# A change to a kernel

A Trainium2 kernel in raw Bass. Each change is traced through the code before it is run; then its result is given, and at the end why.

## The inputs

From the reference program:

~~~python
kernel_name = 'mk_xattn_ffn_d1_seqx_r8_ae4e09'
~~~

The reference program's inputs, by name, type and shape:

~~~text
x: float32 [8, 128, 128]
ctx_1024: float32 [8, 128, 128]
L0_xattn_wq: float32 [128, 128]
L0_xattn_bq: float32 [128]
L0_xattn_wk: float32 [128, 128]
L0_xattn_bk: float32 [128]
L0_xattn_wv: float32 [128, 128]
L0_xattn_bv: float32 [128]
L0_xattn_wo: float32 [128, 128]
L0_xattn_bo: float32 [128]
L0_ffn_norm_scale: float32 [128]
L0_ffn_gate_w: float32 [32, 128]
L0_ffn_gate_b: float32 [32]
L0_ffn_w1: float32 [32, 256, 128]
L0_ffn_b1: float32 [32, 256]
L0_ffn_w2: float32 [32, 128, 128]
L0_ffn_b2: float32 [32, 128]
~~~

## The kernel

This version passes the check below. Parts that the changes do not touch are left out, as marked.

~~~python
from contextlib import ExitStack
import numpy as np
import concourse.bass as bass
from concourse import mybir
F32 = mybir.dt.float32
BF16 = mybir.dt.bfloat16
I32 = mybir.dt.int32
U32 = mybir.dt.uint32
ALU = mybir.AluOpType
ACT = mybir.ActivationFunctionType
AX = mybir.AxisListType
P = 128
B = 8
D = 128
H = 16
DK = D // H
G = 4
HP = H // 2
E = 32
K = 4
FF = 128
TOK = B * P
TILES = 64
PAIRS = TILES // 2
U = 4
ROW = D + 4
LIMIT = 7.0
ALPHA = 1.702
EPS = 1e-5
C_ID, C_TRI, C_IOTA, C_BASE, C_CODE, C_P, C_DUMMY, C_STEP = 0, 128, 256, 288, 320, 352, 353, 417
C_PAIR = C_STEP + B
C_END = C_PAIR + 1
NB = 3 * D
# ... lines 34 to 47 left out
def build(nc, x, ctxT, wqT, wkvT, small_b, woT, bo, scale, gateT, gate_b, w1T, w2T, b12, consts, out):
    ctx = ExitStack()
    def sb(name, shape, dt=F32):
        return ctx.enter_context(nc.sbuf_tensor(name, shape, dt))
    def sem(name):
        return ctx.enter_context(nc.semaphore(name))
    with ctx:
        routed = nc.dram_tensor("routed", (E * TOK, ROW), F32, kind="Internal").ap()
        returned = nc.dram_tensor("returned", (K * TOK + TILES * P, D), F32, kind="Internal").ap()
        bias_d = nc.dram_tensor("bias_parts", (3, P * 96), BF16, kind="Internal").ap()
# ... lines 58 to 66 left out
        sc_sb = sb("sc_sb", [P, D])
        gate_sb = sb("gate_sb", [P, E])
        gb_sb = sb("gb_sb", [P, E])
        g_sb = sb("g_sb", [P, E])
# ... lines 71 to 81 left out
        tri_bf = sb("tri_bf", [P, P], BF16)
        id_bf = sb("id_bf", [P, P], BF16)
        sel = sb("sel", [P, HP, P], BF16)
        ones_bf = sb("ones_bf", [P, P], BF16)
# ... lines 86 to 120 left out
        rows = sb("rows", [P, 2, K, ROW])
        tT = sb("tT", [P, P])
        top = sb("top", [P, 8])
        topi = sb("topi", [P, 8], U32)
# ... lines 125 to 130 left out
        m_bf = sb("m_bf", [P, E], BF16)
        m_sum = sb("m_sum", [P, E], BF16)
# ... lines 133 to 168 left out
        scores = [ctx.enter_context(nc.psum_tensor(f"scores{i}", [P, 1024], F32)) for i in range(2)]
        bank = [scores[0][:, 0:512], scores[0][:, 512:1024], scores[1][:, 0:512], scores[1][:, 512:1024]]
        bank += [ctx.enter_context(nc.psum_tensor(f"bank{i}", [P, 512], F32))[:, :] for i in range(4, 8)]
        turned = [bank[4].bitcast(BF16), bank[5].bitcast(BF16)]
        m_turned = bank[7][:, 0:P // 2].bitcast(BF16)
        g_ps = bank[4][:, 0:E]
        rank_ps = bank[4][:, E:2 * E]
        cst_ld = sem("cst_ld")
# ... lines 177 to 201 left out
        p1_done = sem("p1_done")
        v_done = sem("v_done")
        r1_done = sem("r1_done")
        p2_done = sem("p2_done")
        kpart_done = sem("kpart_done")
        qpart_done = sem("qpart_done")
        k_mm = sem("k_mm")
        q_mm = sem("q_mm")
        k_done = sem("k_done")
        q_done = sem("q_done")
        x_ld = [sem("x_ld0"), sem("x_ld1")]
# ... lines 213 to 215 left out
        st_mm = [sem("st_mm0"), sem("st_mm1")]
        exp_done = [sem("exp_done0"), sem("exp_done1")]
        max_done = sem("max_done")
        neg_done = sem("neg_done")
# ... lines 220 to 222 left out
        m_turn_mm = sem("m_turn_mm")
        mT_done = sem("mT_done")
        pv_mm = sem("pv_mm")
        oT_done = sem("oT_done")
        o_mm = sem("o_mm")
        rden_done = sem("rden_done")
        on_done = sem("on_done")
        onT_mm = sem("onT_mm")
        onT_done = sem("onT_done")
# ... lines 232 to 240 left out
        tT_mm = sem("tT_mm")
        tT_done = sem("tT_done")
        gate_mm = sem("gate_mm")
        g_done = sem("g_done")
        top_done = sem("top_done")
# ... lines 246 to 248 left out
        m_done = sem("m_done")
        rank_mm = sem("rank_mm")
        msum_done = sem("msum_done")
# ... lines 252 to 294 left out
        def steps(fn, engine):
            fn(0, 0, True, False, False, True)
            fn(0, 1, True, True, False, True)
            with engine.Fori(1, B // 2 - 1) as n:
                fn(n, 0, True, True, True, True)
                fn(n, 1, True, True, True, True)
            fn(B // 2 - 1, 0, True, True, True, True)
            fn(B // 2 - 1, 1, True, True, True, False)
            fn(B // 2, 0, False, True, True, False)
            fn(B // 2, 1, False, False, True, False)
        def pair_steps(fn, engine):
            for i in range(U):
                fn(0, i, True, True, i >= 2, i >= 3)
            for i in range(U):
                fn(1, i, True, True, True, True)
            with engine.Fori(2, PAIRS // U - 1) as n:
                for i in range(U):
                    fn(n, i, True, True, True, True)
            for i in range(U):
                fn(PAIRS // U - 1, i, i < U - 1, True, True, True)
            for i in range(3):
                fn(PAIRS // U, i, False, False, i < 2, True)
        def from_slot(n, i, q):
            return not isinstance(n, int) or U * n + i >= q
        def table(engine, kind, row, start, count, top):
            _, vals = nc.values_load_multi_w_load_instructions(
                tab[0:1, row, bass.ds(start, count)], engines=(kind,), min_val=0, max_val=top,
                skip_runtime_bounds_check_because="the plan clamps the expert to E-1 and the row to the expert's")
            return list(vals)
        @block.sync
        def _(sp):
# ... lines 326 to 337 left out
            sp.dma_start(wo_sb[:, :], woT).then_inc(wo_ld, 16)
            sp.dma_start(gate_sb[:, :], gateT).then_inc(wo_ld, 16)
            sp.dma_start(b_sb[:, :], b12).then_inc(bias_ld, 16)
            sp.wait_ge(zero_set, 1)
# ... lines 342 to 368 left out
            def load_pairs(n, again):
                for i in range(U):
                    if i % 2 == 0:
                        r = table(sp, mybir.EngineType.SP, 1, 2 * U * n + 2 * i, 4, E * TOK - P)
                    if again:
                        sp.wait_ge(xtT_mm, U * n + i - U + 1)
                        sp.wait_ge(code_done, U * n + i - U + 1)
                    for h in range(2):
                        sp.dma_start(xt[:, i, h, :], routed[bass.ds(r[2 * (i % 2) + h], P), :]).then_inc(xt_ld[i], 16)
# ... lines 378 to 383 left out
                src = returned[0:K * TOK, :].rearrange("(k b p) d -> b p k d", k=K, p=P)
                sp.dma_start(fin[:, b, :, :], src[b]).then_inc(fin_ld[b], 16)
            for b in range(B):
                sp.wait_ge(acc_done, K * (b + 1))
                sp.dma_start(out[b * P:(b + 1) * P, :], acc[:, b, :]).then_inc(out_st, 16)
            sp.wait_ge(out_st, 16 * B)
        @block.gpsimd
        def _(pool):
            pool.memset(zeros[:, :], 0.0).then_inc(zero_set, 1)
            pool.memset(half_neg[:, :], -0.5).then_inc(pool_set, 1)
            pool.memset(v_ext[:, :, :, :], 0.0).then_inc(pool_set, 1)
            pool.memset(mx_part[:, :, :], 0.0).then_inc(pool_set, 1)
            pool.memset(rows[:, :, :, :], 0.0).then_inc(pool_set, 1)
            pool.memset(m_sum[:, :], 0.0).then_inc(msum_done, 1)
            for par in range(2):
                pool.sem_inc(sent_rows[par], 1)
            pool.wait_ge(pool_set, 4)
            pool.memset(v_ext[:, :, :, DK:DK + 1], 1.0).then_inc(pool_set, 1)
            for h in range(2):
                pool.wait_ge(ve1_done, h + 1)
                pool.tensor_tensor(rs1[:, 4 * h:4 * h + 4], ve1[:, 4 * h:4 * h + 4], half_neg[:, 0:4],
                                   ALU.pow).then_inc(rs1_done, 1)
            pool.wait_ge(x_ld[0], 16)
            pool.wait_ge(x_ld[1], 16)
            pool.wait_ge(ln_ld, 48)
            pool.tensor_tensor(xbo[:, :, :], x_sb[:, :, :], bo_sb[:, None, :].to_broadcast([P, B, D]),
                               ALU.add).then_inc(xbo_done, 1)
            def scatter(par, ks):
                for k in ks:
                    pool.indirect_dma_start(
                        out=routed, out_offset=bass.IndirectOffsetOnAxis(ap=pos[:, par, k:k + 1], axis=0),
                        in_=rows[:, par, k, :], in_offset=None).then_inc(sent[par], 16)
            def step(n, par, a, b, c, p):
                t = 2 * n + par
                if c:
                    pool.wait_ge(sent_rows[par], n)
                    pool.sem_inc(pool_turn, 1)
                    code = cst[:, bass.ds(C_CODE + K * (t - 2), K)]
                    pool.tensor_copy(rows[:, par, :, D], code).then_inc(code_set, 1)
                    pool.wait_ge(rank_mm, t - 1)
                    pool.tensor_tensor(m_sum[:, :], m_sum[:, :], m_bf[:, :], ALU.add).then_inc(msum_done, 1)
                    pool.wait_ge(code_set, t - 1)
                    pool.wait_ge(pos_done, t - 1)
                    pool.wait_ge(filled, 16)
                    pool.sem_inc(pool_turn, 1)
                    scatter(par, (0, 1))
                if b:
                    pool.wait_ge(ve2_done, t)
                    pool.tensor_tensor(rs2[:, :], ve2[:, :], half_neg[:, 0:1], ALU.pow).then_inc(rs2_done, 1)
                if c:
                    scatter(par, (2, 3))
            steps(step, pool)
            pool.wait_ge(ve3_done, 1)
            pool.tensor_tensor(rs3[:, :], ve3[:, :], half_neg[:, :], ALU.pow).then_inc(rs3_done, 1)
            def pstep(n, i, xin, work, mid, end):
                if end:
                    q, buf = U * n + i, (i + 1) % U
                    pool.wait_ge(ysb_done, q - 2)
                    pool.wait_ge(dest_done, q - 2)
                    pool.sem_inc(pool_turn, 1)
                    for h in range(2):
                        pool.indirect_dma_start(
                            out=returned,
                            out_offset=bass.IndirectOffsetOnAxis(ap=dest[:, buf, h:h + 1], axis=0),
                            in_=y_sb[:, buf, h, :], in_offset=None).then_inc(back[buf], 16)
            pair_steps(pstep, pool)
        @block.scalar
        def _(act):
            act.dma_start(bo_sb[:, :], bo.to_broadcast([P, D])).then_inc(ln_ld, 16)
            act.dma_start(sc_sb[:, :], scale.to_broadcast([P, D])).then_inc(ln_ld, 16)
            act.dma_start(gb_sb[:, :], gate_b.to_broadcast([P, E])).then_inc(ln_ld, 16)
            def copy(dst, src):
                return act.activation(dst, src, ACT.Copy)
            for h in range(2):
                act.wait_ge(yT_mm, h + 1)
                copy(yT_all[:, 4 * h:4 * h + 4, :], bank[h]).then_inc(yT_done, 1)
            def project_out(r, par):
                act.wait_ge(proj_mm, r + 1)
                kq = bank[6][:, 0:2 * D].rearrange("p (i h d) -> p i h d", i=2, h=H)
                copy(parts[:, 1, :, 0:7:3, :], kq[:, 1, :, None, :].to_broadcast([P, H, 3, DK]))
                copy(parts[:, 0, :, 0:3, :], kq[:, 0, :, None, :].to_broadcast([P, H, 3, DK])).then_inc(p1_done, 1)
                copy(v_ext[:, par, :, 0:DK],
                     bank[6][:, 2 * D:3 * D].rearrange("p (h d) -> p h d", h=H)).then_inc(v_done, 1)
            def exp_half(half, t):
                act.wait_ge(st_mm[half], t)
                act.activation(pT[:, half, :, :, :], scores[half][:, :].rearrange("p (j i s) -> p j i s", j=2, i=HP // 2),
                               ACT.Exp, scale=float(DK) ** -0.5).then_inc(exp_done[half], 1)
            def step(n, par, a, b, c, p):
                t = 2 * n + par
                if b:
                    act.wait_ge(m_turn_mm, t)
                    copy(mT_sb[:, :], m_turned).then_inc(mT_done, 1)
                if a:
                    act.wait_ge(k_mm, t + 1)
                    copy(qk_sb[:, par, 1, :, :], turned[0].rearrange("p (i s) -> p i s", i=HP)).then_inc(k_done, 1)
                if c:
                    act.wait_ge(tT_mm, t - 1)
                    copy(tT[:, :], bank[6][:, 0:P]).then_inc(tT_done, 1)
                if b:
                    exp_half(0, t)
                    exp_half(1, t)
                    act.wait_ge(pv_mm, t)
                    copy(oT[:, :, :], bank[7]).then_inc(oT_done, 1)
                if p:
                    project_out(t + 1, 1 - par)
                if b:
                    act.wait_ge(onT_mm, t)
                    copy(onT[:, :], bank[5][:, 0:P]).then_inc(onT_done, 1)
            act.wait_ge(pool_set, 5)
            project_out(0, 0)
            steps(step, act)
            act.wait_ge(wsub_done, 1)
            act.activation(ew[:, :, :], ew[:, :, :], ACT.Exp).then_inc(ew_done, 1)
            def pstep(n, i, xin, work, mid, end):
                q, par = U * n + i, i % 2
                if xin:
                    act.wait_ge(xtT_mm, q + 2)
                    copy(xtT[:, 1 - par, :, :], bank[5 - par][:, 0:2 * P]).then_inc(xtT_done, 1)
                if mid:
                    act.wait_ge(hidT_mm, q - 1)
                    copy(hidT[:, par, :, :], bank[6 + par][:, 0:2 * P]).then_inc(hidT_done, 1)
                if end:
                    buf = (i + 1) % U
                    act.wait_ge(y_mm, q - 2)
                    if from_slot(n, i, U + 3):
                        act.wait_ge(back[buf], 32 * (n if i == U - 1 else n - 1))
                    copy(y_sb[:, buf, :, :], bank[3 - par][:, 0:2 * D]).then_inc(ysb_done, 1)
                if work:
                    act.wait_ge(glu_done, q + 1)
                    act.activation(sg[:, par, :, :], glu[:, par, :, :], ACT.Sigmoid, scale=ALPHA).then_inc(sg_done, 1)
            act.wait_ge(xtT_mm, 1)
            copy(xtT[:, 0, :, :], bank[4][:, 0:2 * P]).then_inc(xtT_done, 1)
            pair_steps(pstep, act)
        @block.tensor
        def _(pe):
            pe.wait_ge(cst_ld, 16)
            for b in range(B):
                if b % 4 == 0:
                    pe.wait_ge(y_done, b + 4)
                ins = pe.transpose(bank[b // 4][:, (b % 4) * P:(b % 4 + 1) * P], y_all[:, b, :], ident)
                if b % 4 == 3:
                    ins.then_inc(yT_mm, 1)
            def busy(k):
                for _ in range(k):
                    pe.matmul(bank[7], ones_bf[:, :], sel[:, 0:4, :], start=True, stop=True)
            def project(n, r, par):
                if isinstance(n, int):
                    yT, cT = yT_all[:, r, :], cT_all[:, r, :]
                else:
                    pe.wait_ge(yc_ld[par], 32 * n)
                    yT, cT = yc[:, par, 0, :], yc[:, par, 1, :]
                pe.matmul(bank[6][:, D:3 * D], ones_bf[0:3, :], small_rows[:, D:3 * D], start=True, stop=False)
                pe.matmul(bank[6][:, D:3 * D], cT, wkv_sb[:, :], start=False, stop=True)
                pe.matmul(bank[6][:, 0:D], ones_bf[0:3, :], small_rows[:, 0:D], start=True, stop=False)
                pe.matmul(bank[6][:, 0:D], yT, wq_sb[:, :], start=False, stop=True).then_inc(proj_mm, 1)
            def turn_parts(par_bank, which):
                for i in range(HP):
                    src = parts[:, which, 2 * i:2 * i + 2, :, :].rearrange("p h s d -> p (h s d)")
                    ins = pe.transpose(turned[par_bank][:, i * P:(i + 1) * P], src, id_bf[:, :])
                return ins
            def split_head(par, which, i, jj):
                return qk_sb[64 * jj:64 * jj + 64, par, which, i, :]
            def scores_half(half, par):
                for l in range(HP // 2):
                    for jj in range(2):
                        i = HP // 2 * half + l
                        ins = pe.matmul(scores[half][:, 512 * jj + P * l:512 * jj + P * l + P],
                                        split_head(par, 0, i, jj), split_head(par, 1, i, jj), start=True, stop=True)
                ins.then_inc(s_mm[half], 1)
            def shifted_half(half, par):
                for l in range(HP // 2):
                    for jj in range(2):
                        i = HP // 2 * half + l
                        dst = scores[half][:, 512 * jj + P * l:512 * jj + P * l + P]
                        pe.matmul(dst, sel[64 * jj:64 * jj + 64, i, :], mT_sb[64 * jj:64 * jj + 64, :],
                                  start=True, stop=False)
                        ins = pe.matmul(dst, split_head(par, 1, i, jj), split_head(par, 0, i, jj),
                                        start=False, stop=True)
                ins.then_inc(st_mm[half], 1)
            def weigh_values(half, par):
                for g in range(2 * half, 2 * half + 2):
                    for j in range(G):
                        h = G * g + j
                        ins = pe.matmul(bank[7][32 * j:32 * j + 32, g * P:(g + 1) * P], v_ext[:, par, h, :],
                                        pT[:, half, h % 2, h // 2 - HP // 2 * half, :], start=True, stop=True)
                return ins
            def step(n, par, a, b, c, p):
                t = 2 * n + par
                if b:
                    pe.wait_ge(mpart_done, t)
                    pe.transpose(m_turned, mx_part[:, :, :].rearrange("p j c -> p (j c)"), id_bf[:, :]).then_inc(m_turn_mm, 1)
                if a:
                    pe.wait_ge(kpart_done, t + 1)
                    if c:
                        pe.wait_ge(on_done, t - 1)
                    turn_parts(0, 1).then_inc(k_mm, 1)
                    pe.wait_ge(qpart_done, t + 1)
                    if c:
                        pe.wait_ge(x2_done, t - 1)
                    turn_parts(1, 0).then_inc(q_mm, 1)
                if b:
                    pe.wait_ge(mT_done, t)
                    shifted_half(0, 1 - par)
                if c:
                    pe.wait_ge(tmp_done, t - 1)
                    if a:
                        pe.wait_ge(r1_done, t + 1)
                        pe.wait_ge(v_done, t + 1)
                    pe.transpose(bank[6][:, 0:P], tmp[:, :], ident).then_inc(tT_mm, 1)
                    pe.wait_ge(tT_done, t - 1)
                    if a:
                        pe.wait_ge(k_done, t + 1)
                    else:
                        pe.wait_ge(on_done, t - 1)
                    pe.matmul(g_ps, tT[:, :], gate_sb[:, :], start=True, stop=True).then_inc(gate_mm, 1)
                if b:
                    shifted_half(1, 1 - par)
                if b:
                    pe.wait_ge(exp_done[0], t)
                    if c:
                        pe.wait_ge(oT_done, t - 1)
                    pe.wait_ge(v_done, t)
                    weigh_values(0, 1 - par)
                if a:
                    pe.wait_ge(k_done, t + 1)
                    pe.wait_ge(q_done, t + 1)
                    scores_half(0, par)
                if b:
                    pe.wait_ge(exp_done[1], t)
                    weigh_values(1, 1 - par).then_inc(pv_mm, 1)
                if a:
                    scores_half(1, par)
                if c:
                    pe.wait_ge(m_done, t - 1)
                    pe.wait_ge(msum_done, t - 1)
                    pe.matmul(rank_ps, tri_bf[:, :], m_bf[:, :], start=True, stop=False)
                    pe.matmul(rank_ps, ones_bf[:, :], m_sum[:, :], start=False, stop=True).then_inc(rank_mm, 1)
                if p:
                    if not c:
                        pe.wait_ge(r1_done, t + 1)
                        pe.wait_ge(v_done, t + 1)
                    project(n, t + 1, 1 - par)
                if b:
                    pe.wait_ge(oT_done, t)
                    busy(0)
                    if c:
                        pe.wait_ge(place_done, t - 1)
                    for g in range(G):
                        ins = pe.transpose(bank[4][:, g * P:(g + 1) * P], oT[:, g, :], ident)
                    ins.then_inc(o_mm, 1)
                    busy(2)
                    pe.wait_ge(on_done, t)
                    pe.transpose(bank[5][:, 0:P], on[:, :], ident).then_inc(onT_mm, 1)
                    busy(2)
                    pe.wait_ge(onT_done, t)
                    pe.matmul(bank[5][:, P:P + D], onT[:, :], wo_sb[:, :], start=True, stop=True).then_inc(wo_mm, 1)
                    busy(2)
            pe.wait_ge(const_set, 5)
            pe.wait_ge(wqkv_ld, 32)
            pe.wait_ge(c_ld[0], 16)
            pe.wait_ge(sbias_out, 16)
            pe.wait_ge(yT_done, 1)
            project(0, 0, 0)
            pe.wait_ge(yT_done, 2)
            pe.wait_ge(c_ld[1], 16)
            pe.wait_ge(wo_ld, 32)
            steps(step, pe)
            pe.wait_ge(msum_done, B + 1)
            pe.wait_ge(place_done, B)
            pe.matmul(bank[7][0:TILES, 0:E], ones_bf[:, 0:TILES], m_sum[:, :], start=True, stop=True).then_inc(cnt_mm, 1)
            pe.wait_ge(diag_done, 1)
            pe.matmul(bank[6][:, 0:4 * TILES], ones_f[0:TILES, :], diag[:, :, :], start=True, stop=True).then_inc(plan_mm, 1)
            def turn_rows(n, i):
                pe.wait_ge(xt_ld[i], 32 * n + 32)
                for h in range(2):
                    ins = pe.transpose(bank[4 + i % 2][:, h * P:(h + 1) * P], xt[:, i, h, 0:D], ident)
                ins.then_inc(xtT_mm, 1)
            ex = {}
            def pstep(n, i, xin, work, mid, end):
                q, par = U * n + i, i % 2
                if xin:
                    if from_slot(n, i, 1):
                        pe.wait_ge(xtT_done, q)
                    turn_rows(n if i < U - 1 else n + 1, (i + 1) % U)
                if i % 2 == 0:
                    if work:
                        ex["h"] = table(pe, mybir.EngineType.PE, 0, 2 * U * n + 2 * i, 4, E - 1)
                    if end:
                        ex["y"] = table(pe, mybir.EngineType.PE, 0, 2 * U * n + 2 * i - 6,
                                        2 if isinstance(n, int) and q == PAIRS + 2 else 4, E - 1)
                elif end and not from_slot(n, i, 4):
                    ex["y"] = [None, None] + table(pe, mybir.EngineType.PE, 0, 0, 2, E - 1)
                if mid:
                    pe.wait_ge(hid_done, q - 1)
                    if from_slot(n, i, 4):
                        pe.wait_ge(hidT_done, q - 3)
                    for h in range(2):
                        ins = pe.transpose(bank[6 + par][:, h * P:(h + 1) * P], hid[:, par, h, :], ident)
                    ins.then_inc(hidT_mm, 1)
                if end:
                    pe.wait_ge(hidT_done, q - 2)
                    for h in range(2):
                        e = ex["y"][2 * par + h]
                        dst = bank[3 - par][:, h * D:(h + 1) * D]
                        pe.matmul(dst, ones_bf[0:3, :], bias_rows[0:3, bass.ds(e * D + E * 2 * FF, D)],
                                  start=True, stop=False)
                        ins = pe.matmul(dst, hidT[:, 1 - par, h, :], w2_sb[:, bass.ds(e, 1), :],
                                        start=False, stop=True)
                    ins.then_inc(y_mm, 1)
                if work:
                    pe.wait_ge(xtT_done, q + 1)
                    if from_slot(n, i, 2):
                        pe.wait_ge(lin_done, q - 1)
                    for h in range(2):
                        e = ex["h"][2 * par + h]
                        dst = bank[par][:, h * 2 * FF:(h + 1) * 2 * FF]
                        pe.matmul(dst, ones_bf[0:3, :], bias_rows[0:3, bass.ds(e * (2 * FF), 2 * FF)],
                                  start=True, stop=False)
                        ins = pe.matmul(dst, xtT[:, par, h, :], w1_sb[:, bass.ds(e, 1), :],
                                        start=False, stop=True)
                    ins.then_inc(h_mm, 1)
            pe.wait_ge(ffw_ld, 16 * 2 * B)
            pe.wait_ge(bias_out, 48)
            pe.wait_ge(inv_done, 1)
            turn_rows(0, 0)
            pair_steps(pstep, pe)
        @block.vector
        def _(dve):
            def split3(src, mid, dst, done):
                dve.tensor_copy(dst[:, 0, :], src).then_inc(done, 1)
                dve.wait_ge(done, 1)
                dve.tensor_tensor(mid[:, 0, :], src, dst[:, 0, :], ALU.subtract).then_inc(done, 1)
                dve.wait_ge(done, 2)
                dve.tensor_copy(dst[:, 1, :], mid[:, 0, :]).then_inc(done, 1)
                dve.wait_ge(done, 3)
                dve.tensor_tensor(mid[:, 1, :], mid[:, 0, :], dst[:, 1, :], ALU.subtract).then_inc(done, 1)
                dve.wait_ge(done, 4)
                dve.tensor_copy(dst[:, 2, :], mid[:, 1, :]).then_inc(done, 1)
            for h in range(2):
                dve.wait_ge(x_ld[h], 16)
                for b in range(4 * h, 4 * h + 4):
                    dve.bn_stats(st1[:, b, :], x_sb[:, b, :]).then_inc(st1_done, 1)
                for b in range(4 * h, 4 * h + 4):
                    dve.wait_ge(st1_done, b + 1)
                    dve.bn_aggr(mv1[:, b, :], st1[:, b, :]).then_inc(mv1_done, 1)
                dve.wait_ge(mv1_done, 4 * h + 4)
                dve.tensor_scalar(ve1[:, 4 * h:4 * h + 4], mv1[:, 4 * h:4 * h + 4, 1], EPS, None,
                                  ALU.add).then_inc(ve1_done, 1)
            dve.wait_ge(sbias_ld, 16)
            split3(sb_row[:, :], sb_res, sb_part, ssplit)
            for b in range(B):
                dve.wait_ge(rs1_done, b // 4 + 1)
                dve.tensor_scalar(y_all[:, b, :], x_sb[:, b, :], mv1[:, b, 0:1], rs1[:, b:b + 1],
                                  ALU.subtract, ALU.mult).then_inc(y_done, 1)
            dve.wait_ge(cst_ld, 16)
            dve.memset(ones_bf[:, :], 1.0).then_inc(const_set, 1)
            dve.tensor_copy(id_bf[:, :], ident).then_inc(const_set, 1)
            dve.tensor_copy(tri_bf[:, :], cst[:, C_TRI:C_TRI + P]).then_inc(const_set, 1)
            dve.tensor_scalar(sel[:, :, :], cst[:, C_IOTA:C_IOTA + HP, None].to_broadcast([P, HP, P]),
                              cst[:, C_PAIR:C_PAIR + 1], None, ALU.is_equal).then_inc(const_set, 1)
            dve.memset(ones_f[:, :], 1.0).then_inc(const_set, 1)
            dve.memset(ones_e[:, :], 1.0).then_inc(const_set, 1)
            dve.wait_ge(pool_set, 5)
            dve.wait_ge(xbo_done, 1)
            dve.wait_ge(ln_ld, 48)
            dve.wait_ge(bias_ld, 16)
            def second_part(which, slots):
                dve.tensor_copy(parts[:, which, :, slots, :],
                                res[:, which, :, None, :].to_broadcast([P, H, 3, DK])).then_inc(p2_done, 1)
            def third_part(which, second, slots, done):
                dve.tensor_tensor(parts[:, which, :, slots, :], res[:, which, :, None, :].to_broadcast([P, H, 2, DK]),
                                  parts[:, which, :, second, :], ALU.subtract).then_inc(done, 1)
            def row_max(half, jj):
                return dve.tensor_reduce(mx[:, jj, HP // 2 * half:HP // 2 * (half + 1)],
                                         scores[half][:, 512 * jj:512 * jj + 512].rearrange("p (i t) -> p i t", i=HP // 2),
                                         AX.X, ALU.max).then_inc(max_done, 1)
            def step(n, par, a, b, c, p):
                t = 2 * n + par
                if b:
                    dve.wait_ge(max_done, 4 * t)
                    dve.tensor_scalar(mx_part[:, :, 0:HP], mx[:, :, :], -1.0, None, ALU.mult).then_inc(neg_done, 1)
                if a:
                    dve.wait_ge(v_done, t + 1)
                    dve.tensor_tensor(res[:, :, :, :], bank[6][:, 0:2 * D].rearrange("p (i h d) -> p i h d", i=2, h=H),
                                      parts[:, :, :, 0, :], ALU.subtract).then_inc(r1_done, 1)
                if b:
                    dve.wait_ge(neg_done, t)
                    dve.scalar_tensor_tensor(out=mx_res[:, :, :], in0=mx[:, :, :], scalar=-1.0,
                                             in1=mx_part[:, :, 0:HP], op0=ALU.mult, op1=ALU.subtract).then_inc(mres_done, 1)
                if a:
                    dve.wait_ge(r1_done, t + 1)
                    second_part(1, slice(1, 8, 3))
                if b:
                    dve.wait_ge(mres_done, t)
                    dve.tensor_copy(mx_part[:, :, HP:2 * HP], mx_res[:, :, :]).then_inc(mhi_done, 1)
                if c:
                    dve.wait_ge(wo_mm, t - 1)
                    dve.tensor_tensor(x2[:, bass.ds(t - 2, 1), :], bank[5][:, P:P + D], xbo[:, bass.ds(t - 2, 1), :],
                                      ALU.add).then_inc(x2_done, 1)
                if b:
                    dve.wait_ge(mhi_done, t)
                    dve.tensor_tensor(mx_part[:, :, 2 * HP:3 * HP], mx_res[:, :, :], mx_part[:, :, HP:2 * HP],
                                      ALU.subtract).then_inc(mpart_done, 1)
                if a:
                    second_part(0, slice(3, 6))
                    dve.wait_ge(p2_done, 2 * t + 1)
                if c:
                    dve.wait_ge(x2_done, t - 1)
                if a:
                    third_part(1, slice(1, 5, 3), slice(2, 6, 3), kpart_done)
                if c:
                    dve.bn_stats(st2[:, :], x2[:, bass.ds(t - 2, 1), :]).then_inc(st2_done, 1)
                    dve.wait_ge(st2_done, t - 1)
                if a:
                    dve.wait_ge(p2_done, 2 * t + 2)
                    third_part(0, slice(3, 5), slice(6, 8), qpart_done)
                if c:
                    dve.bn_aggr(mv2[:, :], st2[:, :]).then_inc(mv2_done, 1)
                    dve.wait_ge(mv2_done, t - 1)
                    dve.tensor_scalar(ve2[:, :], mv2[:, 1:2], 1.0 + EPS, EPS * EPS, ALU.mult, ALU.add).then_inc(ve2_done, 1)
                    dve.scalar_tensor_tensor(out=tmp[:, :], in0=x2[:, bass.ds(t - 2, 1), :], scalar=mv2[:, 0:1],
                                             in1=sc_sb[:, :], op0=ALU.subtract, op1=ALU.mult).then_inc(tmp_done, 1)
                if a:
                    dve.wait_ge(q_mm, t + 1)
                    dve.tensor_copy(qk_sb[:, par, 0, :, :], turned[1].rearrange("p (i s) -> p i s", i=HP)).then_inc(q_done, 1)
                if c:
                    dve.wait_ge(tmp_done, t - 1)
                    dve.wait_ge(rs2_done, t - 1)
                    dve.wait_ge(sent_rows[par], n)
                    dve.tensor_scalar(rows[:, par, :, 0:D], tmp[:, None, :].to_broadcast([P, K, D]), rs2[:, 0:1], None,
                                      ALU.mult).then_inc(t_done, 1)
                    dve.wait_ge(gate_mm, t - 1)
                    dve.scalar_tensor_tensor(out=g_sb[:, :], in0=g_ps, scalar=rs2[:, 0:1], in1=gb_sb[:, :],
                                             op0=ALU.mult, op1=ALU.add).then_inc(g_done, 1)
                    dve.wait_ge(g_done, t - 1)
                    dve.sem_inc(dve_turn, 1)
                    dve.max(top[:, :], g_sb[:, :]).then_inc(top_done, 1)
                    dve.wait_ge(top_done, t - 1)
                    dve.tensor_copy(top_all[:, bass.ds(t - 2, 1), :], top[:, 0:K]).then_inc(keep_done, 1)
                    dve.max_index(topi[:, :], top[:, :], g_sb[:, :]).then_inc(topi_done, 1)
                    dve.wait_ge(topi_done, t - 1)
                    dve.tensor_tensor(hot[:, :, :], cst[:, None, C_IOTA:C_IOTA + E].to_broadcast([P, K, E]),
# ... lines 826 to 855 left out
                if b:
                    dve.wait_ge(rden_done, t)
                    dve.tensor_tensor(on[:, :].rearrange("p (h d) -> p h d", h=H), o16[:, :, 0:DK],
                                      rden[:, :, :].to_broadcast([P, H, DK]), ALU.mult).then_inc(on_done, 1)
                if a:
                    row_max(1, 1)
                if not b and not c:
                    split3(b_sb[:, :], b_res, b_part, bsplit)
            steps(step, dve)
# ... lines 865 to 937 left out
            def pstep(n, i, xin, work, mid, end):
                q, par = U * n + i, i % 2
                if end:
                    buf = (i + 1) % U
                    if from_slot(n, i, U + 3):
                        dve.wait_ge(back[buf], 32 * (n if i == U - 1 else n - 1))
                    dve.wait_ge(code_done, q - 2)
                    dve.sem_inc(dve_turn, 1)
# ... lines 946 to 965 left out
            for b in range(B):
                dve.wait_ge(fin_ld[b], 16)
                for k in range(K):
                    if k:
                        dve.wait_ge(acc_done, K * b + k)
                    dve.scalar_tensor_tensor(out=acc[:, b, :], in0=fin[:, b, k, :], scalar=w_all[:, b, k:k + 1],
                                             in1=xr[:, b, :] if k == 0 else acc[:, b, :],
                                             op0=ALU.mult, op1=ALU.add).then_inc(acc_done, 1)
def kernel(x, ctx_1024, L0_xattn_wq, L0_xattn_bq, L0_xattn_wk, L0_xattn_bk, L0_xattn_wv, L0_xattn_bv,
# ... lines 975 to 997 left out
    args = {k: nc.dram_tensor(f"in_{k}", v.shape, mybir.dt.from_np(v.dtype), kind="ExternalInput").ap()
            for k, v in arrays.items()}
    out = nc.dram_tensor("out_0", (TOK, D), F32, kind="ExternalOutput").ap()
# ... lines 1001 to 1004 left out
~~~

## The check

Each version is built for the chip and then run in the instruction-level simulator with its race detector on. The run must end, and the outputs must be finite and agree with the reference within bounds. A version can fail by a data race, a semaphore race, a deadlock, NaN or inf, wrong values, a read of memory that it has not written, or a refusal by the build. The simulator fills memory that was never written with NaN and refuses most reads of bytes that still belong to an earlier tile.

## Change 1, to the kernel above

~~~diff
--- before.py
+++ after.py
@@ -581,29 +581,15 @@
                     if c:
                         pe.wait_ge(x2_done, t - 1)
                     turn_parts(1, 0).then_inc(q_mm, 1)
-                if b:
-                    pe.wait_ge(mT_done, t)
-                    shifted_half(0, 1 - par)
                 if c:
                     pe.wait_ge(tmp_done, t - 1)
                     if a:
                         pe.wait_ge(r1_done, t + 1)
                         pe.wait_ge(v_done, t + 1)
                     pe.transpose(bank[6][:, 0:P], tmp[:, :], ident).then_inc(tT_mm, 1)
-                    pe.wait_ge(tT_done, t - 1)
-                    if a:
-                        pe.wait_ge(k_done, t + 1)
-                    else:
-                        pe.wait_ge(on_done, t - 1)
-                    pe.matmul(g_ps, tT[:, :], gate_sb[:, :], start=True, stop=True).then_inc(gate_mm, 1)
-                if b:
-                    shifted_half(1, 1 - par)
-                if b:
-                    pe.wait_ge(exp_done[0], t)
-                    if c:
-                        pe.wait_ge(oT_done, t - 1)
-                    pe.wait_ge(v_done, t)
-                    weigh_values(0, 1 - par)
+                if b:
+                    pe.wait_ge(mT_done, t)
+                    shifted_half(0, 1 - par)
                 if a:
                     pe.wait_ge(k_done, t + 1)
                     pe.wait_ge(q_done, t + 1)
@@ -613,16 +599,16 @@
                     weigh_values(1, 1 - par).then_inc(pv_mm, 1)
                 if a:
                     scores_half(1, par)
-                if c:
-                    pe.wait_ge(m_done, t - 1)
-                    pe.wait_ge(msum_done, t - 1)
-                    pe.matmul(rank_ps, tri_bf[:, :], m_bf[:, :], start=True, stop=False)
-                    pe.matmul(rank_ps, ones_bf[:, :], m_sum[:, :], start=False, stop=True).then_inc(rank_mm, 1)
                 if p:
                     if not c:
                         pe.wait_ge(r1_done, t + 1)
                         pe.wait_ge(v_done, t + 1)
                     project(n, t + 1, 1 - par)
+                if c:
+                    pe.wait_ge(m_done, t - 1)
+                    pe.wait_ge(msum_done, t - 1)
+                    pe.matmul(rank_ps, tri_bf[:, :], m_bf[:, :], start=True, stop=False)
+                    pe.matmul(rank_ps, ones_bf[:, :], m_sum[:, :], start=False, stop=True).then_inc(rank_mm, 1)
                 if b:
                     pe.wait_ge(oT_done, t)
                     busy(0)
~~~

### Trace

1. The hunks, in order, all in PE's `step`.
   - Hunk 1 moves `shifted_half(0, 1 - par)` with its `mT_done` wait after the `tmp` transpose. It touches `scores[0]` (banks 0 and 1), bank 6, `st_mm[0]` and `tT_mm`.
   - Hunk 1 also deletes the `tT_done` wait, the `k_done`/`on_done` choice and the `g_ps` matmul with `gate_mm` (bank 4).
   - Hunk 1 deletes `shifted_half(1, 1 - par)`, which writes `scores[1]` and increments `st_mm[1]`.
   - Hunk 1 deletes `pe.wait_ge(exp_done[0], t)`, `oT_done` at t-1, `v_done` at t, and `weigh_values(0, 1 - par)` (bank 7).
   - Hunk 2 moves the rank matmuls (bank 4, `rank_mm`) after `project` (bank 6, `proj_mm`).

2. The moved `shifted_half(0)`. For t=0, b is false. For t=1 the call is `fn(0, 1, True, True, False, True)`, so c is false and the move changes no order there. PE transposes `m_turned`, turns both parts, waits `mT_done` >= 1 and writes `scores[0]`; the last matmul raises `st_mm[0]` to 1. At t=2 the transpose needs `tmp_done` >= 1, which is a DVE increment at c. The move alone puts no new operand on PE.

3. Does the lost `exp_done[0]` wait leave `scores[0]` unprotected? At t=1, PE now runs these lines after `shifted_half(0, 0)`:
   `pe.wait_ge(k_done, t + 1)`, `pe.wait_ge(q_done, t + 1)`, `scores_half(0, par)`.
   `scores_half(0, 1)` writes `scores[half][:, 512 * jj + P * l:...]`, that is all eight 128-column blocks of banks 0 and 1, each with `start=True`.
   ACT at t=1 runs `exp_half(0, 1)`: it waits `st_mm[0]` >= 1 and reads all 1024 columns of `scores[0]` into `pT[:, 0]`. The write must come after this read.

4. The two remaining waits are tested as substitutes.
   - `k_done` >= 2: ACT's order at t=1 is the `mT_sb` copy, the `qk_sb` copy that increments `k_done`, and only then `exp_half(0, t)`. So `k_done` is raised before the exponential is issued and says nothing of its completion.
   - `q_done` >= 2: this comes from DVE's copy of `turned[1]`. Before it at t=1, DVE waits on `max_done` 4, `v_done` 2, `neg_done`, `r1_done`, `mres_done`, `mhi_done`, `p2_done` and `q_mm` 2. The `v_done` value 2 comes from `project_out(1, 1)`, run by ACT at t=0. None of these follows `exp_done[0]`, and all of this stretch is printed.
   - The `exp_done[1]` wait stands after `scores_half(0, par)`, so it is too late.
   No semaphore orders PE's write after ACT's read.

5. Can both accesses be reached? `st_mm[0]` becomes 1 when PE finishes `shifted_half(0, 0)`, so ACT is released. PE has already issued `q_mm` for t=1, and DVE can answer with `q_done` 2 without any further PE work. `k_done` 2 comes from ACT before the exponential. Both engines can therefore reach banks 0 and 1 with no order, in all four quadrants: PE writes 128 partitions and ACT reads 128. The Trainium skill's PSUM page says the chip neither arbitrates nor stalls two engines on one bank and quadrant, raises `PSUM_COLLISION`, and corrupts reads. Here the bytes also overlap. This is a race on the first trip with b.

6. Who now raises `st_mm[1]`? The only printed increment is `ins.then_inc(st_mm[half], 1)` in `shifted_half`, and the only remaining call has half 0. ACT at t=1, after `exp_half(0, 1)`, calls `exp_half(1, 1)`, which waits `st_mm[1]` >= 1. The count stays 0. PE, after `scores_half(0, 1)`, waits `exp_done[1]` >= 1, which only that exponential raises. PE and ACT stop there for good. This is a certain deadlock, but PE passes `scores_half(0, 1)` and ACT issues `exp_half(0, 1)` before either stops.

7. `gate_mm` has also lost its only printed increment. DVE at t=2 waits `gate_mm` >= t-1 = 1 before `g_sb`, and ACT's `tT_done` no longer has a PE reader. That would be a second hang, but t=2 is never completed by PE because of step 6.

8. The lost `weigh_values(0)` would leave columns 0 to 255 of bank 7 without the values that ACT copies to `oT`. ACT never reaches that copy at t=1, since `exp_half(1, 1)` blocks first. The deleted `v_done` and `oT_done` waits went with these matmuls; `weigh_values(1)` would still use bank 7, but it is behind the blocked wait.

9. Hunk 2: for a middle t the rank matmuls still wait `m_done` and `msum_done` at t-1, and still precede the `oT` transposes into bank 4, which wait `place_done`. `project` writes bank 6 and rank writes bank 4, so the swap shares no bank. The DVE lines of that stretch are partly left out. At t=1, c is false, so this hunk plays no part before the stop.

10. Weighing. Two faults appear at t=1, neither dependent on data. The unordered write of `scores[0]` against ACT's exponential read is met first, while both engines still run; the wait for `st_mm[1]` can only be noticed once everything has stalled. With the race detector on, the expected first failure is the data race on banks 0 and 1. The deadlock is the close alternative, if the stall is what gets reported.

Verdict before the run: it fails with a data race (chance of passing: 1 in 100).

### Result

The version failed with a data race.

~~~text
PsumBankConflict: PSUM bank conflict (core 0): Activation READ(scores0) and the earlier PE WRITE(scores0) both use PSUM bank 0, partitions 0-31, and nothing orders them: the earlier instruction is PE instruction #88 and engine Activation is only synchronized with PE instructions through #81.
Prior Instruction I-1065 :  PE Matmult out=[dt.float32@scores0_set+384:[[1024, 128], [1, 128]]] in=[dt.bfloat16@qk_sb_set+3456:[[4096, 64], [1, 128]], dt.bfloat16@qk_sb_set+2432:[[4096, 64], [1, 128]]] start_tensor_calc=True stop_tensor_calc=True tile_size=(64, 128) tile_position=(0, 0) 
Current Instruction I-672 : ACT Activation wait:S[st_mm0]>=1 out=[dt.float32@pT_set:[[2048, 128], [1, 1024]]] in=[dt.float32@scores0_set:[[1024, 128], [1, 1024]], 0, 0.3535533905932738, 0] func=ActivationFunctionType.Exp  update:S[exp_done0]++1
~~~

## Trying a fix

Steps 3 to 5 found this: I-1065, PE #88, is the `scores_half(0, par)` write; I-672 is the `scores0` exponential, ordered only through PE #81. Restore the `exp_done[0]` wait, plus the producers lost in steps 6 to 8, between the moved `shifted_half(0)` and `scores_half(0)`.

~~~diff
--- before.py
+++ after.py
@@ -591,4 +591,18 @@
                     pe.wait_ge(mT_done, t)
                     shifted_half(0, 1 - par)
+                if c:
+                    pe.wait_ge(tT_done, t - 1)
+                    if a:
+                        pe.wait_ge(k_done, t + 1)
+                    else:
+                        pe.wait_ge(on_done, t - 1)
+                    pe.matmul(g_ps, tT[:, :], gate_sb[:, :], start=True, stop=True).then_inc(gate_mm, 1)
+                if b:
+                    shifted_half(1, 1 - par)
+                    pe.wait_ge(exp_done[0], t)
+                    if c:
+                        pe.wait_ge(oT_done, t - 1)
+                    pe.wait_ge(v_done, t)
+                    weigh_values(0, 1 - par)
                 if a:
                     pe.wait_ge(k_done, t + 1)
~~~

The `exp_done[0]` wait puts PE's next write of `scores[0]` after ACT's read. The restored work also supplies `st_mm[1]`, `gate_mm` and the first half of bank 7. Both moves stay: the `tmp` transpose needs nothing from `shifted_half(0)`, and `project` keeps its bank 6 waits. The remaining risk is `project` waiting on `yc_ld` before rank is issued, since SP's loads are left out; a cycle there looks unlikely. Chance of passing: 90 in 100.

The patched version passed the check.

The run confirms that the restored waits and matmuls complete with the moved `shifted_half(0)` and rank matmuls, though the patched version was not run on a chip. The fault is cured and both moves stay; only the deletions are given up. The forecast's view of the `yc_ld` wait rested on left-out SP lines. The pass shows no cycle there. The move of the rank matmuls was not tested alone, so it is not proven harmless by itself.

## Why change 1 failed

The deciding rule is in the Trainium skill's PSUM page: two engines on one bank and quadrant must be ordered by a semaphore. Before the change, `pe.wait_ge(exp_done[0], t)` stood ahead of `scores_half(0, par)` and supplied that order. On a chip, by that page, the overlap raises `PSUM_COLLISION` and colliding reads return wrong data. Here the write also destroys scores that are not yet read.

The trace in hindsight. The forecast was right, and by the right cause: steps 3 to 5 decided it.

The result settles step 10's doubt whether the race or the stall is reported first. The missing `st_mm[1]` and `gate_mm` increments of steps 6 and 7 are real from the printed code, but their hangs were not run; the patched version has both increments back.

Step 9's account of the moved rank matmuls leaned partly on DVE lines left out. The failing run did not test it, but the patched version keeps `project` ahead of the rank matmuls and passes, which bears it out for this check.

To carry over. When a change deletes a block of matmuls with its waits, check whether a deleted wait also guarded a later rewrite of the PSUM banks that another engine is still reading, and whether the block held the only increment of a semaphore still waited on.
